# A change to a kernel

A Trainium2 kernel in raw Bass. Each change is traced through the code before it is run; then its result is given, and at the end why.

## The inputs

From the reference program:

~~~python
kernel_name = 'mk_decoder_preln_d1_seqx_r2_47ac77'
~~~

The reference program's inputs, by name, type and shape:

~~~text
x: float32 [16, 224, 512]
ctx_1024: float32 [16, 750, 512]
mask_1x1xSxS2_fk1: float32 [1, 1, 224, 750]
L0_attn_norm_w: float32 [512]
L0_attn_W_in: float32 [512, 2048]
L0_attn_conv_w: float32 [1024, 4]
L0_attn_conv_b: float32 [1024]
L0_attn_W_x: float32 [1024, 96]
L0_attn_W_dt: float32 [64, 1024]
L0_attn_b_dt: float32 [1024]
L0_attn_A_log: float32 [1024, 16]
L0_attn_D: float32 [1024]
L0_attn_W_out: float32 [1024, 512]
L0_xattn_Wq: float32 [512, 512]
L0_xattn_bq: float32 [512]
L0_xattn_Wk: float32 [512, 512]
L0_xattn_bk: float32 [512]
L0_xattn_Wv: float32 [512, 512]
L0_xattn_bv: float32 [512]
L0_xattn_Wo: float32 [512, 512]
L0_xattn_bo: float32 [512]
L0_ffn_w1: float32 [2048, 512]
L0_ffn_b1: float32 [2048]
L0_ffn_w2: float32 [512, 2048]
L0_ffn_b2: float32 [512]
~~~

## The kernel

This version passes the check below. Parts that the changes do not touch are left out, as marked.

~~~python
from contextlib import ExitStack
import numpy as np
import concourse.bass as bass
from concourse import mybir
P = 128
F32 = mybir.dt.float32
F32R = mybir.dt.float32r
ALU = mybir.AluOpType
ACT = mybir.ActivationFunctionType
AX_X = mybir.AxisListType.X
BANK = 512
EPS = 1e-5
NEG_INF_SCALE = -1e9
LOG1P_SMALL = 2.0 ** -8
class Memory:
    def __init__(self, nc, stack, prefix):
        self.nc, self.stack, self.prefix = nc, stack, prefix
    def sbuf(self, name, shape, dtype=F32):
        return self.stack.enter_context(self.nc.sbuf_tensor(self.prefix + name, shape, dtype))
# ... lines 20 to 22 left out
    def inside(self, name, shape, start, dtype=F32):
        return self.nc.alloc_sbuf_tensor_at(self.prefix + name, shape, dtype, offset=start)
# ... lines 25 to 33 left out
class Steps:
    def __init__(self, engine, sem):
        self.engine, self.sem, self.count = engine, sem, 0
    def after(self, instruction):
        instruction.then_inc(self.sem, 1)
        self.count += 1
    def settle(self):
        self.engine.wait_ge(self.sem, self.count)
class Shared:
    def __init__(self, mem, D, F):
        start = mem.arena("shared", [P, D // P, F])
        row = 4 * F
        def parts(name, first):
            return [mem.inside(f"{name}_{n}", [P, D // P, D], start + (first + r) * row, F32R)
                    for n, r in (("hi", 1), ("lo", 0))]
        self.w_in = [mem.inside(f"w_in{i}", [P, D // P, 2 * P], start + i * row // 2) for i in range(3)]
# ... lines 50 to 55 stand in the diff
    engine = steps.engine
    steps.after(engine.tensor_tensor(tmp, guess, guess, ALU.mult))
    steps.settle()
    steps.after(engine.tensor_tensor(tmp, tmp, value, ALU.mult))
    steps.settle()
    steps.after(engine.tensor_scalar(tmp, tmp, -0.5, 1.5, ALU.mult, ALU.add))
    steps.settle()
    return engine.tensor_tensor(out, tmp, guess, ALU.mult)
def mamba_phase(nc, t, x1_dram, bc_dram, du_dram, v_dram, mv1, wsum, shared):
    B, L, D = t["x"].shape
    TT = L // 2
    KD = D // P
    DI = t["W_out"].shape[0]
    M = DI // P
# ... lines 70 to 74 left out
    TAPS = t["conv_w"].shape[1]
    DA = 2
    RING = 8
    REPS = 3
    PAIRS = M // 2
    SLOTS = G4 * M
# ... lines 81 to 87 left out
    WINS = len(shared.w_in)
    KC = 125
    CHUNKS = t["ctxT"].shape[2] // KC
# ... lines 91 to 93 left out
    with ExitStack() as stack:
        mem = Memory(nc, stack, "a_")
# ... lines 96 to 104 left out
        ident = mem.sbuf("ident", [P, P])
# ... lines 106 to 119 left out
        hT = mem.sbuf("hT", [P, KD, L])
# ... lines 121 to 135 left out
        S = mem.semaphores(
            "weights", "w_out_in", "w_in0", "w_in1", "w_in2", "wk_in", "wv_in", "ctx0", "ctx1",
            "v_ps", "v", "v_out0", "v_out1",
            "xin0", "xin1", "xin2", "xin3", "xout0", "xout1", "xout2", "xout3", "piece", "bc_stored",
            "bc0", "bc1", "du_out", "rep0", "rep1", "rep2",
            "a_exp", "const", "log_small", "squares", "guess", "gain", "h", "res", "hT_ps", "hT", "x_ps", "z_ps",
# ... lines 142 to 158 left out
        def rows(buffer):
# ... lines 160 to 162 left out
        def tensor_program():
            freed = [None] * BANKS
            turn = [0]
            def take_bank(unit, sem, value):
# ... lines 167 to 192 left out
            def project(b, name, pair):
                pe.wait_ge(S["hT"], 2 * (b + 1))
                unit = in_unit(b, name, pair)
                pe.wait_ge(S[f"w_in{unit % WINS}"], 16 * (unit // WINS + 1))
# ... lines 197 to 259 left out
        def scalar_program():
            steps = Steps(act, S["act_step"])
            def decays(g):
# ... lines 263 to 269 left out
                for q in range(Q):
                    e = act.activation(rows(states[:, g % DA, :])[:, q, 1:ROW], rep[tile % REPS][:, j, 0, :], ACT.Exp,
                                       scale=a_neg[:, g % SLOTS, q:q + 1])
                e.then_inc(S["dA"], 1)
            def guess_rsqrt(b):
# ... lines 275 to 277 left out
                act.activation(guess[:], guess[:], ACT.Exp, scale=-0.5).then_inc(S["guess"], 1)
            def normalise(b):
# ... lines 280 to 282 left out
                for i in range(2):
                    act.activation(h[:, i, :], xt[b % XS][:, i, :], ACT.Identity, scale=rsqrt[:, 1, i:i + 1],
                                   bias=gain[:, 0, i:i + 1]).then_inc(S["h"], 1)
                act.wait_ge(S["h"], 2 * (b + 1))
                for i in range(2):
                    e = act.activation(xt[b % XS][:, i, :], xt[b % XS][:, i, :], ACT.Identity, scale=gain[:, 1, i:i + 1],
                                       bias=gain[:, 2, i:i + 1])
                e.then_inc(S["res"], 1)
            def keep_hT(b):
                if b:
                    act.wait_ge(S["z_ps"], PAIRS * b)
                for half in range(2):
                    act.wait_ge(S["hT_ps"], 2 * b + half + 1)
# ... lines 296 to 299 left out
                    e.then_inc(S["hT"], 1)
            def keep_v(b, c):
# ... lines 302 to 305 left out
                act.activation(v_out[n % 2][0:KC, :], work[0:KC, bank_of["v", b, c], :], ACT.Copy).then_inc(S["v"], 1)
            def last_tap(b, pair):
                bank = bank_of["x", b, pair]
                act.wait_ge(S["x_ps"], PAIRS * b + pair + 1)
                if b:
                    act.wait_ge(S["dt"], b)
                for j in range(2):
                    m = 2 * pair + j
                    tap = act.activation(conv[:, m, :], work[:, bank, j * L:(j + 1) * L], ACT.Identity,
                                         scale=conv_w[:, m, TAPS - 1:TAPS], bias=conv_b[:, m:m + 1])
                tap.then_inc(S["tap"], 1)
            def keep_z(b, pair):
                bank = bank_of["z", b, pair]
                act.wait_ge(S["z_ps"], PAIRS * b + pair + 1)
# ... lines 320 to 344 left out
            def softplus_parts(b, pair):
                n = PAIRS * b + pair
                cols = slice(2 * pair, 2 * pair + 2)
# ... lines 348 to 355 left out
                act.activation(view, conv[:, cols, :], ACT.Square, scale=3.0 ** -0.5,
                               bias=series_bias[:]).then_inc(S["square"], 1)
            def softplus_log(b, pair):
                n = PAIRS * b + pair
                cols = slice(2 * pair, 2 * pair + 2)
# ... lines 361 to 419 left out
        def vector_program():
# ... lines 421 to 445 left out
            def softplus_series(b, pair):
                cols = slice(2 * pair, 2 * pair + 2)
# ... lines 448 to 455 left out
            def scan_states(g):
# ... lines 457 to 461 left out
                dve.tensor_tensor_scan(state if g % G4 else whole, state, whole, 0.0, ALU.mult,
                                       ALU.add).then_inc(S["scan"], 1)
# ... lines 464 to 470 left out
            def add_y(turn_of):
# ... lines 472 to 475 left out
                dve.tensor_tensor(dst, dst, yps[:, 0:2 * L].rearrange("p (j l) -> p j l", j=2),
                                  ALU.add).then_inc(S["y"], 1)
            def add_residual(b, i):
                bank = bank_of["o", b, i]
                dve.wait_ge(S["o_ps"], 2 * b + i + 1)
                dve.wait_ge(S["res"], b + 1)
                dve.tensor_tensor(xt[b % XS][:, i, :], xt[b % XS][:, i, :], work[0:TT, bank, :],
                                  ALU.add).then_inc(S["sum"], 1)
# ... lines 484 to 487 left out
            def split_hi():
                dve.wait_ge(S["wk_in"], 16)
                dve.tensor_copy(shared.k[0][:], shared.raw_k[:]).then_inc(S["kv_hi"], 1)
# ... lines 491 to 522 left out
        def gpsimd_program():
            steps = Steps(pool, S["pool_step"])
            def squares_of(b):
# ... lines 526 to 530 left out
                pool.tensor_scalar(squares[:, 1, :], mv[:, :, 1], 1.0 + EPS, EPS * EPS, ALU.mult,
                                   ALU.add).then_inc(S["squares"], 1)
            def gains(b):
                pool.wait_ge(S["guess"], b + 1)
                pool.wait_ge(S["squares"], b + 1)
                if b:
                    pool.wait_ge(S["res"], b)
# ... lines 538 to 542 left out
            def inputs(g):
# ... lines 544 to 548 left out
                if g >= RING:
                    pool.wait_ge(S["y_ps"], (g - RING) // G4 + 1)
# ... lines 551 to 557 left out
            def softplus_sum(b):
                pool.wait_ge(S["part"], PAIRS * (b + 1))
                pool.wait_ge(S["log_part"], PAIRS * (b + 1))
                pool.tensor_tensor(dt, dt, conv[:], ALU.add).then_inc(S["dt"], 1)
# ... lines 562 to 566 left out
            def gate(b):
                pool.wait_ge(S["y"], PAIRS * (b + 1))
# ... lines 569 to 596 left out
        def sync_program():
# ... lines 598 to 636 left out
            def load_wk():
                for n in range(CHUNKS * B - 2, CHUNKS * B):
                    sp.wait_ge(S[f"v_out{n % 2}"], 16 * (n // 2 + 1))
                sp.dma_start(shared.raw_k[:], t["Wk"].rearrange("(k p) d -> p k d", p=P)).then_inc(S["wk_in"], 16)
            def load_w_in(b, name, pair):
                unit = in_unit(b, name, pair)
                if unit >= WINS:
                    before = unit - WINS
                    sp.wait_ge(S["z_ps" if before % 2 else "x_ps"], before // 2 + 1)
                first = 2 * pair * P + (DI if name == "z" else 0)
                sp.dma_start(w_in[unit % WINS][:],
                             t["W_in"].rearrange("(k p) m -> p k m", p=P)[:, :, first:first + 2 * P]
                             ).then_inc(S[f"w_in{unit % WINS}"], 16)
            def load_ctx(n):
                if n >= 2:
                    sp.wait_ge(S["v_ps"], 2 * (n - 1))
                b, first = n // (CHUNKS // 2), n % (CHUNKS // 2) * 2 * KC
# ... lines 654 to 656 left out
            def store_v(b, c):
                n = CHUNKS * b + c
                sp.wait_ge(S["v"], n + 1)
                sp.dma_start(v_dram[b, c * KC:(c + 1) * KC, :], v_out[n % 2][0:KC, :]).then_inc(S[f"v_out{n % 2}"], 16)
# ... lines 661 to 703 left out
def rstd_of_rows(act, steps, mem, S, mv, rstd):
    dve = steps.engine
    rows, tiles, _ = mv.shape
    var_eps, guess, tmp = (mem.sbuf(n, [rows, tiles]) for n in ("row_var", "row_guess", "row_tmp"))
    dve.tensor_scalar(var_eps[:], mv[:, :, 1], EPS, None, ALU.add).then_inc(S["row_var"], 1)
# ... lines 709 to 711 left out
    act.activation(guess[:], guess[:], ACT.Exp, scale=-0.5).then_inc(S["row_guess"], 1)
    dve.wait_ge(S["row_guess"], 1)
    newton_rsqrt(steps, rstd[:], guess[:], var_eps[:], tmp[:]).then_inc(S["rstd"], 1)
def attention_phase(nc, t, x1_dram, x2_dram, v_dram, mv_dram, mv1, mv2, shared):
    B, D, KEYS = t["ctxT"].shape
    L = x1_dram.shape[1]
    TT = L // 2
    KD = D // P
    HEADS = 16
    DH = D // HEADS
    GROUP = P // DH
    GROUPS = HEADS // GROUP
    SLOTS = HEADS
    KC = 125
    CHUNKS = KEYS // KC
    HALF = KEYS // 2
# ... lines 728 to 734 stand in the diff
    assert KC * CHUNKS == KEYS and CHUNKS % 2 == 0 and 2 * L <= BANK and HPAD <= BANK
    pe, act, dve, pool, sp = nc.tensor, nc.scalar, nc.vector, nc.gpsimd, nc.sync
    with ExitStack() as stack:
        mem = Memory(nc, stack, "b_")
        wk = shared.k
        wq = mem.sbuf("wq", [P, KD, D])
        wo = mem.sbuf("wo", [P, KD, D])
        bq = mem.sbuf("bq", [P, KD])
        bk = mem.sbuf("bk", [P, KD])
        bv = mem.sbuf("bv", [P, KD])
        bv_wide = mem.sbuf("bv_wide", [P, KD, TT])
        bo = mem.sbuf("bo", [P, D])
# ... lines 747 to 769 stand in the diff
        tps = mem.psum("tps", [P, 2, BANK])
        ups = mem.psum("ups", [P, 2, BANK])
# ... lines 772 to 790 stand in the diff
            def take_bank(unit, sem, value):
                bank = bank_of[unit] = count[0] % 2
                count[0] += 1
                if freed[bank] is not None:
                    pe.wait_ge(*freed[bank])
                freed[bank] = (S[sem], value)
                return bank
            def signal(unit, instruction):
                unit_of[unit] = unit_of.get("last", 0) + 1
                unit_of["last"] = unit_of[unit]
                instruction.then_inc(S["unit"], 1)
            def transpose_h(b, part):
                bank = take_bank(("hT", b, part), "hT", 2 * b + part + 1)
                pe.wait_ge(S["ln"], b + 1)
                for k2 in range(2):
                    for i in range(2):
                        mm = pe.transpose(ups[:, bank, k2 * L + i * TT:k2 * L + (i + 1) * TT],
                                          ln[:, i, (2 * part + k2) * P:(2 * part + k2 + 1) * P], ident[0:TT, 0:TT])
                signal(("hT", b, part), mm)
            def project_k(b, g, half):
                G = b * GROUPS + g
                bank = take_bank(("k", G, half), "k32", 2 * G + half + 1)
                pe.wait_ge(S["ctx_lo"], KD * (b + 1))
                cols = slice(half * HPAD, (half + 1) * HPAD)
                for n, (i, j) in enumerate(TERMS):
                    for k in range(KD):
                        mm = pe.matmul(ups[:, bank, 0:HPAD], wk[i][:, k, g * P:(g + 1) * P], ctx[j][:, k, cols],
                                       start=(n == 0 and k == 0), stop=(n == 2 and k == KD - 1))
                signal(("k", G, half), mm)
            def value_bias():
                bank = take_bank("bv", "bo", 1)
                pe.wait_ge(S["bv"], 1)
# ... lines 823 to 826 left out
                signal("bv", mm)
            def project_q(b, g):
                G = b * GROUPS + g
                bank = take_bank(("q", G, 0), "q32", G + 1)
                pe.wait_ge(S["hT"], 2 * (b + 1))
                if G == 0:
                    pe.wait_ge(S["wq_in"], 16)
                for k in range(KD):
                    mm = pe.matmul(ups[:, bank, 0:L], wq[:, k, g * P:(g + 1) * P], hT[:, k, :],
# ... lines 836 to 867 stand in the diff
                pe.wait_ge(S["rwide"], G + 1)
                for i in range(2):
                    mm = pe.matmul(ups[:, bank, i * TT:(i + 1) * TT], rwide[:, i].rearrange("p j d -> p (j d)"),
                                   ident[0:TT, 0:TT], start=True, stop=True)
                signal(("r", G, 0), mm)
            def weigh_v(b, g):
                G = b * GROUPS + g
                bank = take_bank(("pv", G, 0), "oT", G + 1)
                pe.wait_ge(S["pt_act"], 2 * GROUP * (G + 1))
                pe.wait_ge(S["pt_dve"], GROUP * (G + 1))
                pe.wait_ge(S[f"v{b % 2}"], 16 * (b // 2 + 1))
                for c in range(CHUNKS):
# ... lines 880 to 886 stand in the diff
                pe.wait_ge(S["oT"], GROUPS * (b + 1))
                for g in range(GROUPS):
                    mm = pe.matmul(ups[0:TT, bank, :], oT[b % 2][:, g, i * TT:(i + 1) * TT], wo[:, g, :],
                                   start=(g == 0), stop=(g == GROUPS - 1))
                signal(("o", b, i), mm)
# ... lines 892 to 927 stand in the diff
                if b:
                    act.wait_ge(S["unit"], unit_of["q", b * GROUPS - 1, 0])
                act.activation(hT[:, 2 * part:2 * part + 2, :],
                               ups[:, bank_of["hT", b, part], 0:2 * L].rearrange("p (k l) -> p k l", k=2),
                               ACT.Copy).then_inc(S["hT"], 1)
            def keep_k(G, half):
# ... lines 934 to 942 stand in the diff
                g = G % GROUPS
                act.wait_ge(S["unit"], unit_of["q", G, 0])
# ... lines 945 to 976 stand in the diff
                    act.wait_ge(S["oT"], G)
                act.activation(rb[:], ups[:, bank_of["r", G, 0], 0:L], ACT.Copy).then_inc(S["rb"], 1)
            def sign_w1(k):
# ... lines 980 to 1014 stand in the diff
                if b:
                    dve.wait_ge(S["unit"], unit_of["hT", b - 1, 1])
                else:
                    dve.wait_ge(S["rstd"], 1)
                for i in range(2):
                    e = dve.tensor_scalar(ln[:, i, :], xt[b % 2][:, i, :], mv1[:, 2 * b + i, 0:1],
                                          rstd[:, 2 * b + i:2 * b + i + 1], ALU.subtract, ALU.mult)
                e.then_inc(S["ln"], 1)
            def split_ctx(b, k):
                n = b * KD + k
                dve.wait_ge(S[f"raw{n % RAWS}"], 16 * (n // RAWS + 1))
                if b:
                    dve.wait_ge(S["unit"], unit_of["k", b * GROUPS - 1, 1])
                dve.tensor_copy(ctx[0][:, k, :], raw[n % RAWS][:]).then_inc(S["ctx_hi"], 1)
            def widen_bv():
                dve.tensor_copy(bv_wide[:], bv[:].unsqueeze(2).broadcast_to([P, KD, TT])).then_inc(S["bv"], 1)
            def fold_bv():
# ... lines 1032 to 1074 stand in the diff
                if G:
                    dve.wait_ge(S["unit"], unit_of["r", G - 1, 0])
                steps.after(dve.reciprocal(rsum[:], esum[:, :, g * GROUP:(g + 1) * GROUP]))
                steps.settle()
                for i in range(2):
                    e = dve.tensor_copy(rwide[:, i], rsum[:, i, :].unsqueeze(2).broadcast_to([TT, GROUP, DH]))
                e.then_inc(S["rwide"], 1)
            def scale_o(b, g):
                G = b * GROUPS + g
                dve.wait_ge(S["pv"], G + 1)
                dve.wait_ge(S["rb"], G + 1)
                if b >= 2:
                    dve.wait_ge(S["unit"], unit_of["o", b - 2, 1])
                dve.tensor_tensor(oT[b % 2][:, g, :], ups[:, bank_of["pv", G, 0], 0:L], rb[:],
                                  ALU.mult).then_inc(S["oT"], 1)
            def add_residual(b, i):
                dve.wait_ge(S["unit"], unit_of["o", b, i])
                dve.wait_ge(S["res"], b + 1)
                dve.tensor_tensor(xt[b % 2][:, i, :], xt[b % 2][:, i, :], ups[0:TT, bank_of["o", b, i], :],
                                  ALU.add).then_inc(S["x2"], 1)
            def row_stats(b):
                dve.wait_ge(S["x2"], 2 * (b + 1))
                if b:
                    dve.wait_ge(S["stats"], b)
                for i in range(2):
                    e = dve.bn_stats(stats[:, i, :], xt[b % 2][:, i, :])
                e.then_inc(S["x2_read"], 1)
                dve.wait_ge(S["x2_read"], b + 1)
                for i in range(2):
                    e = dve.bn_aggr(mv2[:, 2 * b + i, :], stats[:, i, :])
                e.then_inc(S["stats"], 1)
# ... lines 1106 to 1125 stand in the diff
                    at = slot - b * SLOTS
                    if at in (-8, -7):
                        split_ctx(b, 2 * (at + 8))
# ... lines 1129 to 1142 stand in the diff
                        add_residual(b, 0)
                    if at == SLOTS + 7:
                        add_residual(b, 1)
        def gpsimd_program():
            last = []
            def in_order():
                if last:
                    pool.wait_ge(*last.pop())
            def split_ctx(b, k):
                n = b * KD + k
                pool.wait_ge(S["ctx_hi"], n + 1)
                if b:
                    pool.wait_ge(S["unit"], unit_of["k", b * GROUPS - 1, 1])
                in_order()
                pool.tensor_tensor(ctx[1][:, k, :], raw[n % RAWS][:], ctx[0][:, k, :].bitcast(F32),
                                   ALU.subtract).then_inc(S["ctx_lo"], 1)
                last.append((S["ctx_lo"], n + 1))
            def add_bo(b):
                pool.wait_ge(S["ln"], b + 1)
                in_order()
                if b == 0:
                    pool.wait_ge(S["bo"], 1)
                for i in range(2):
                    e = pool.tensor_tensor(xt[b % 2][:, i, :], xt[b % 2][:, i, :], bo[0:TT, :], ALU.add)
                e.then_inc(S["res"], 1)
                last.append((S["res"], b + 1))
            for slot in slots:
                for b in range(B):
                    at = slot - b * SLOTS
                    if at in (-8, -7):
                        split_ctx(b, 2 * (at + 8))
                        split_ctx(b, 2 * (at + 8) + 1)
                    if at == -6:
                        add_bo(b)
        def sync_program():
            def load_x1(b):
                if b >= 2:
                    sp.wait_ge(S[f"xout{b % 2}"], 16 * (b // 2))
                    sp.wait_ge(S["x2_read"], b - 1)
                sp.dma_start(xt[b % 2][:], x1_dram[b].rearrange("(i p) d -> p i d", p=TT)).then_inc(S[f"xin{b % 2}"], 16)
            def load_ctx(b, k):
                n = b * KD + k
                if n >= RAWS:
                    sp.wait_ge(S["ctx_lo"], n - RAWS + 1)
                sp.dma_start(raw[n % RAWS][:, 0:KEYS],
                             t["ctxT"][b].rearrange("(k p) s -> p k s", p=P)[:, k, :]).then_inc(S[f"raw{n % RAWS}"], 16)
# ... lines 1189 to 1195 left out
            def load_v(b):
                if b >= 2:
                    sp.wait_ge(S["pv"], GROUPS * (b - 1))
                sp.dma_start(v[b % 2][:], v_dram[b].rearrange("(c p) d -> p c d", p=KC)).then_inc(S[f"v{b % 2}"], 16)
            def load_w1():
                sp.wait_ge(S["unit"], unit_of["k", B * GROUPS - 1, 1])
                sp.dma_start(shared.raw_1[:], t["w1T"].rearrange("(k p) f -> p k f", p=P)).then_inc(S["w1_in"], 16)
            sp.wait_ge(S["pads"], RAWS)
# ... lines 1204 to 1221 left out
        for tile in raw:
            dve.memset(tile[:, KEYS:KPAD], 0.0).then_inc(S["pads"], 1)
# ... lines 1224 to 1227 left out
        act.dma_start(bo[:], t["bo"].partition_broadcast(P)).then_inc(S["rows"], 16)
# ... lines 1229 to 1237 left out
def ffn_phase(nc, t, x2_dram, mv_dram, out, wsum, shared):
    B, L, D = x2_dram.shape
    TILES = 4
    T = TILES * P
    STEPS = B * L // T
    KD = D // P
    F = t["w1"].shape[0]
    FT = F // P
# ... lines 1246 to 1248 left out
    with ExitStack() as stack:
        mem = Memory(nc, stack, "c_")
        s1 = shared.s1
        place = mem.arena("w2", [P, FT, D])
# ... lines 1253 to 1255 left out
        ident = mem.sbuf("ident", [P, P])
# ... lines 1257 to 1264 left out
        ln = mem.sbuf("ln", [P, TILES, D])
        hT = [[mem.sbuf(f"hT{i}_{n}", [P, KD, T], F32R) for n in ("hi", "lo")] for i in range(2)]
# ... lines 1267 to 1269 left out
        tps = mem.psum("tps", [P, BANK])
        fps = mem.psum("fps", [P, 3, BANK])
        ops = mem.psum("ops", [P, TILES, BANK])
        S = mem.semaphores(
            "weights", *(f"w2_{a}" for a in range(KD)), "xin0", "xin1", "xin2", "xout0", "xout1", "xout2",
            "mv_in", "row_var", "row_log", "row_guess", "rstd", "alpha1", "const", "alpha2_ps", "alpha2", "sign",
            "ln", "res", "h_ps", "h_hi", "h_lo", "f_ps", "gelu", "g_hi", "g_lo", "o_ps", "o_tile", "prod", "sum",
            "dve_step")
# ... lines 1278 to 1283 left out
        def tensor_program():
# ... lines 1285 to 1290 left out
            def transpose_h(c, k):
                pe.wait_ge(S["ln"], c + 1)
# ... lines 1293 to 1338 left out
        def scalar_program():
# ... lines 1340 to 1344 left out
            def keep_h(c, k):
# ... lines 1346 to 1348 left out
                act.activation(hT[c % 2][0][:, k, :], tps[:, 0:T], ACT.Copy).then_inc(S["h_hi"], 1)
            def gelu(n):
# ... lines 1351 to 1354 left out
                act.activation(g32[n % 2][:], fps[:, n % 3, 0:T], ACT.Gelu, scale=alpha1[:, f:f + 1],
                               bias=b1[:, f:f + 1]).then_inc(S["gelu"], 1)
# ... lines 1357 to 1365 left out
        def vector_program(steps):
            dve.wait_ge(S["weights"], 16 * 3)
            dve.tensor_scalar(alpha1[:], wsum[:, 0:FT], 1.0 / D, None, ALU.mult).then_inc(S["alpha1"], 1)
            dve.tensor_reduce(alpha2[:], wsum[:, FT:].rearrange("p (r c) -> p r c", c=F // D), AX_X,
                              ALU.add).then_inc(S["const"], 1)
# ... lines 1371 to 1376 left out
            dve.tensor_copy(alpha2_row[:], tps[:, 0:D]).then_inc(S["alpha2"], 1)
            dve.wait_ge(S["alpha2"], 1)
            dve.wait_ge(S["rstd"], 1)
            def normalise(c):
# ... lines 1381 to 1387 left out
                e.then_inc(S["ln"], 1)
            def split_h(c, k):
                hi, lo = hT[c % 2]
                dve.wait_ge(S["h_hi"], c * KD + k + 1)
                dve.tensor_tensor(lo[:, k, :], tps[:, 0:T], hi[:, k, :].bitcast(F32), ALU.subtract).then_inc(S["h_lo"], 1)
# ... lines 1393 to 1416 left out
        def gpsimd_program():
            pool.wait_ge(S["weights"], 16 * 3)
            def add_b2(c):
                pool.wait_ge(S["ln"], c + 1)
                for i in range(TILES):
                    e = pool.tensor_tensor(xt[c % 3][:, i, :], xt[c % 3][:, i, :], b2[:], ALU.add)
                e.then_inc(S["res"], 1)
            def split_g(n):
                hi, lo = gT[n % (LAG + 1)]
                pool.wait_ge(S["g_hi"], n + 1)
                pool.tensor_tensor(lo[:], g32[n % 2][:], hi[:].bitcast(F32), ALU.subtract).then_inc(S["g_lo"], 1)
            def add_out(c):
                pool.wait_ge(S["res"], c + 1)
                for i in range(TILES):
                    m = c * TILES + i
                    pool.wait_ge(S["prod"], m + 1)
                    pool.tensor_tensor(xt[c % 3][:, i, :], xt[c % 3][:, i, :], prod[m % 2][:],
                                       ALU.add).then_inc(S["sum"], 1)
# ... lines 1435 to 1473 left out
def decoder_layer(nc, t, out):
    B, L, D = t["x"].shape
    TT = L // 2
    N = (t["W_x"].shape[1] - t["W_dt"].shape[0]) // 2
    F = t["w1"].shape[0]
# ... lines 1479 to 1484 left out
    with ExitStack() as stack:
        mem = Memory(nc, stack, "")
# ... lines 1487 to 1489 left out
        shared = Shared(mem, D, F)
# ... lines 1491 to 1493 left out
def kernel(**inputs):
# ... lines 1495 to 1508 left out
    arrays = {"x": i["x"], "ctxT": i["ctx_1024"].transpose(0, 2, 1), "mask": i["mask_1x1xSxS2_fk1"][0, 0],
              "ident": np.eye(P, dtype=np.float32), "fold": np.tile(np.eye(32, dtype=np.float32), (4, 1)), **mamba, **xattn, **ffn}
# ... lines 1511 to 1518 left out
~~~

## The check

Each version is built for the chip and then run in the instruction-level simulator with its race detector on. The run must end, and the outputs must be finite and agree with the reference within bounds. A version can fail by a data race, a semaphore race, a deadlock, NaN or inf, wrong values, a read of memory that it has not written, or a refusal by the build. The simulator fills memory that was never written with NaN and refuses most reads of bytes that still belong to an earlier tile.

## Change 1, to the kernel above

~~~diff
--- before.py
+++ after.py
@@ -50,6 +50,7 @@
         self.v_out = [mem.inside(f"v_out{i}", [P, D], start + (6 + i) * row // 4) for i in range(2)]
         self.wv = mem.inside("wv", [P, D // P, D], start + 2 * row)
         self.ctx = [mem.inside(f"ctx{i}", [P, D // P, D // 2], start + (6 + i) * row // 2) for i in range(2)]
+        self.spare = start + 2 * row
         self.raw_k, self.k = mem.inside("raw_k", [P, D // P, D], start), parts("wk", 0)
         self.raw_1, self.s1 = mem.inside("raw_w1", [P, D // P, F], start), mem.inside("s1", [P, D // P, F], start, F32R)
 def newton_rsqrt(steps, out, guess, value, tmp):
@@ -728,7 +729,6 @@
     HPAD = HALF + HALF % 2
     KPAD = 2 * HPAD
     PAIRS = CHUNKS // 2
-    RING = GROUP + 1
     RAWS = 4
     SCALE = float(DH) ** -0.5
     N_ALL = B * SLOTS
@@ -747,23 +747,22 @@
         ident = mem.sbuf("ident", [P, P])
         mask = mem.sbuf("mask", [TT, 2, KEYS])
         rstd = mem.sbuf("rstd", [TT, 2 * B])
-        raw = [mem.sbuf(f"raw{i}", [P, KPAD]) for i in range(RAWS)]
+        raw = [mem.inside(f"raw{i}", [P, KPAD], shared.spare + 4 * i * KPAD) for i in range(RAWS)]
         ctx = [mem.sbuf(f"ctx_{n}", [P, KD, KPAD], F32R) for n in ("hi", "lo")]
         k32 = [mem.sbuf(f"k32_{i}", [P, KPAD]) for i in range(2)]
         q32 = [mem.sbuf(f"q32_{i}", [P, L]) for i in range(2)]
-        k_stack = [mem.sbuf(f"k_stack{j}", [P, KPAD], F32R) for j in range(GROUP)]
-        q_stack = [mem.sbuf(f"q_stack{j}", [P, L], F32R) for j in range(GROUP)]
         v = [mem.sbuf(f"v{i}", [KC, CHUNKS, D]) for i in range(2)]
         xt = [mem.sbuf(f"xt{i}", [TT, 2, D]) for i in range(2)]
         ln = mem.sbuf("ln", [TT, 2, D])
         stats = mem.sbuf("stats", [TT, 2, 6])
         hT = mem.sbuf("hT", [P, KD, L])
-        sc = [mem.sbuf(f"sc{i}", [TT, 2, KEYS]) for i in range(2)]
-        nmax = mem.sbuf("nmax", [TT, 2, HEADS])
+        sc = [mem.sbuf(f"sc{i}", [TT, GROUP, KEYS]) for i in range(2)]
+        half_min = mem.sbuf("half_min", [TT, 2, GROUP])
+        nmax = mem.sbuf("nmax", [TT, 2, GROUP])
         esum = mem.sbuf("esum", [TT, 2, HEADS])
         rsum = mem.sbuf("rsum", [TT, 2, GROUP])
         rwide = mem.sbuf("rwide", [TT, 2, GROUP, DH])
-        pT = [mem.sbuf(f"pT{i}", [KC, CHUNKS, L]) for i in range(RING)]
+        pT = [mem.sbuf(f"pT{i}", [KC, 2, GROUP * CHUNKS, TT]) for i in range(2)]
         rb = mem.sbuf("rb", [P, L])
         oT = [mem.sbuf(f"oT{i}", [P, GROUPS, L]) for i in range(2)]
         sps = mem.psum("sps", [P, 4, BANK])
@@ -772,19 +771,19 @@
         S = mem.semaphores(
             "weights", "wq_in", "rows", "mask_in", "wo_in", "w1_in", *(f"raw{i}" for i in range(RAWS)),
             "xin0", "xin1", "xout0", "xout1", "pads", "row_var", "row_log", "row_guess", "rstd",
-            "ln", "res", "unit", "hT", "ctx_hi", "ctx_lo", "k32", "q32", "v0", "v1", "bv", "bo", "k_hi", "k_lo", "k_again",
-            "q_hi", "q_lo", "s_ps", "stacks", "bq", "mask", "ttr", "exp", "t_ps", "pt_act", "pt_dve",
+            "ln", "res", "unit", "hT", "ctx_hi", "ctx_lo", "k32", "q32", "v0", "v1", "bv", "bo",
+            "s_ps", "bq", "mask", "ttr", "nmax", "exp", "t_ps", "pt_act", "pt_dve",
             "rwide", "rb", "pv", "oT", "x2", "x2_read", "stats", "stats_out", "dve_step")
         TERMS = ((0, 0), (0, 1), (1, 0))
         slots = range(-13, B * SLOTS + SLOTS // 2 + 1)
         unit_of, bank_of = {}, {}
-        def heads_before(G):
-            return GROUP * (G - 1)
-        def quadrant(n, turn):
-            start = (n + turn) % GROUP * DH
-            return slice(start, start + DH)
         def pairs_of(tile):
             return tile // PAIRS, tile % PAIRS
+        def place(m, pair):
+            first = m % 2 * 2 * CHUNKS + 4 * pair
+            return pT[m // GROUP % 2][:, m // 2 % 2, first:first + 4, :]
+        def transposed(tile):
+            return tps[0:KC, tile % 2, 0:4 * TT].rearrange("p (c l) -> p c l", c=4)
         def tensor_program():
             freed = [None, None]
             count = [0]
@@ -836,32 +835,30 @@
                                    start=(k == 0), stop=(k == KD - 1))
                 signal(("q", G, 0), mm)
             def scores(n):
-                pe.wait_ge(S["k_hi"], n + 1)
-                pe.wait_ge(S["k_lo"], n + 1)
-                pe.wait_ge(S["k_again"], n + 1)
-                pe.wait_ge(S["q_hi"], n + 1)
-                pe.wait_ge(S["q_lo"], n + 1)
-                for i in range(2):
-                    if n:
-                        pe.wait_ge(S["ttr"], 2 * (n - 1) + i + 1)
-                    for half in range(2):
-                        mm = pe.matmul(sps[0:TT, 2 * i + half, 0:HPAD], q_stack[n % GROUP][:, i * TT:(i + 1) * TT],
-                                       k_stack[n % GROUP][:, half * HALF:half * HALF + HPAD], start=True, stop=True)
-                    mm.then_inc(S["s_ps"], 1)
-            def transpose_p(n, pair):
-                tile = n * PAIRS + pair
-                pe.wait_ge(S["exp"], 2 * (n + 1))
+                G, i, half = n // GROUP, n // 2 % 2, n % 2
+                pe.wait_ge(S["k32"], 2 * (G + 1))
+                pe.wait_ge(S["q32"], G + 1)
+                if n:
+                    pe.wait_ge(S["ttr"], GROUP * n)
+                for j in range(GROUP):
+                    rows = slice(j * DH, (j + 1) * DH)
+                    mm = pe.matmul(sps[0:TT, j, 0:HALF], q32[G % 2][rows, i * TT:(i + 1) * TT],
+                                   k32[G % 2][rows, half * HALF:(half + 1) * HALF], start=True, stop=True)
+                mm.then_inc(S["s_ps"], 1)
+            def transpose_p(m, pair):
+                tile = m * PAIRS + pair
+                pe.wait_ge(S["exp"], 2 * m + (1 if pair == 0 else 2))
                 if tile >= 2:
-                    m, before = pairs_of(tile - 2)
+                    n, before = pairs_of(tile - 2)
                     if before == 1:
-                        pe.wait_ge(S["pt_dve"], m + 1)
+                        pe.wait_ge(S["pt_dve"], n + 1)
                     else:
-                        pe.wait_ge(S["pt_act"], 2 * m + before // 2 + 1)
-                for c2 in range(2):
-                    c = 2 * pair + c2
-                    for i in range(2):
-                        mm = pe.transpose(tps[0:KC, tile % 2, c2 * L + i * TT:c2 * L + (i + 1) * TT],
-                                          sc[n % 2][:, i, c * KC:(c + 1) * KC], ident[0:TT, 0:TT])
+                        pe.wait_ge(S["pt_act"], 2 * n + before // 2 + 1)
+                for c in range(4):
+                    head, chunk = divmod(4 * pair + c, CHUNKS)
+                    mm = pe.transpose(tps[0:KC, tile % 2, c * TT:(c + 1) * TT],
+                                      sc[m // 2 % 2][:, 2 * (m % 2) + head, chunk * KC:(chunk + 1) * KC],
+                                      ident[0:TT, 0:TT])
                 mm.then_inc(S["t_ps"], 1)
             def spread_sums(G):
                 bank = take_bank(("r", G, 0), "rb", G + 1)
@@ -880,7 +877,7 @@
                     for j in range(GROUP):
                         mm = pe.matmul(ups[j * DH:(j + 1) * DH, bank, 0:L],
                                        v[b % 2][:, c, (g * GROUP + j) * DH:(g * GROUP + j + 1) * DH],
-                                       pT[(G * GROUP + j) % RING][:, c, :], start=(c == 0), stop=(c == CHUNKS - 1))
+                                       pT[G % 2][:, :, j * CHUNKS + c, :], start=(c == 0), stop=(c == CHUNKS - 1))
                 mm.then_inc(S["pv"], 1)
             def out_proj(b, i):
                 bank = take_bank(("o", b, i), "x2", 2 * b + i + 1)
@@ -892,36 +889,36 @@
             pe.wait_ge(S["weights"], 16 * 4)
             value_bias()
             for slot in slots:
-                before = 1 <= slot <= N_ALL
+                before = 2 <= slot <= N_ALL + 1
                 if 0 <= slot < N_ALL:
                     scores(slot)
                 if before:
-                    transpose_p(slot - 1, 0)
+                    transpose_p(slot - 2, 0)
                 for b in range(B):
                     at = slot - b * SLOTS
-                    if -6 <= at < -6 + SLOTS and (at + 6) % 4 == 0:
-                        project_k(b, (at + 6) // 4, 0)
-                    if -5 <= at < -5 + SLOTS and (at + 5) % 4 == 0:
-                        project_k(b, (at + 5) // 4, 1)
                     if -4 <= at < -4 + SLOTS and (at + 4) % 4 == 0:
-                        project_q(b, (at + 4) // 4)
-                    if 5 <= at < 5 + SLOTS and (at - 5) % 4 == 0:
-                        weigh_v(b, (at - 5) // 4)
+                        project_k(b, (at + 4) // 4, 0)
+                    if -3 <= at < -3 + SLOTS and (at + 3) % 4 == 0:
+                        project_k(b, (at + 3) // 4, 1)
+                    if -2 <= at < -2 + SLOTS and (at + 2) % 4 == 0:
+                        project_q(b, (at + 2) // 4)
+                    if 6 <= at < 6 + SLOTS and (at - 6) % 4 == 0:
+                        weigh_v(b, (at - 6) // 4)
                 if before:
-                    transpose_p(slot - 1, 1)
+                    transpose_p(slot - 2, 1)
                 for b in range(B):
                     at = slot - b * SLOTS
                     if at == -5:
                         transpose_h(b, 0)
                         transpose_h(b, 1)
-                    if 5 <= at < 5 + SLOTS and (at - 5) % 4 == 0:
-                        spread_sums(b * GROUPS + (at - 5) // 4)
+                    if 6 <= at < 6 + SLOTS and (at - 6) % 4 == 0:
+                        spread_sums(b * GROUPS + (at - 6) // 4)
                     if at == SLOTS + 4:
                         out_proj(b, 0)
                     if at == SLOTS + 7:
                         out_proj(b, 1)
                 if before:
-                    transpose_p(slot - 1, 2)
+                    transpose_p(slot - 2, 2)
         def scalar_program():
             def keep_hT(b, part):
                 act.wait_ge(S["unit"], unit_of["hT", b, part])
@@ -934,9 +931,7 @@
                 g = G % GROUPS
                 act.wait_ge(S["unit"], unit_of["k", G, half])
                 if G >= 2:
-                    act.wait_ge(S["k_lo"], heads_before(G))
-                    act.wait_ge(S["k_hi"], heads_before(G))
-                    act.wait_ge(S["k_again"], heads_before(G))
+                    act.wait_ge(S["s_ps"], GROUP * (G - 1))
                 act.activation(k32[G % 2][:, half * HPAD:(half + 1) * HPAD], ups[:, bank_of["k", G, half], 0:HPAD],
                                ACT.Identity, bias=bk[:, g:g + 1]).then_inc(S["k32"], 1)
             def keep_q(G):
@@ -945,32 +940,25 @@
                 if G == 0:
                     act.wait_ge(S["bq"], 1)
                 if G >= 2:
-                    act.wait_ge(S["q_lo"], heads_before(G))
+                    act.wait_ge(S["s_ps"], GROUP * (G - 1))
                 act.activation(q32[G % 2][:], ups[:, bank_of["q", G, 0], 0:L], ACT.Identity, bias=bq[:, g:g + 1],
                                scale=SCALE).then_inc(S["q32"], 1)
-            def stack_k_again(n):
-                G = n // GROUP
-                act.wait_ge(S["k32"], 2 * (G + 1))
-                if n >= GROUP:
-                    act.wait_ge(S["s_ps"], 2 * (n - GROUP + 1))
-                act.activation(k_stack[n % GROUP][quadrant(n, 2), :], k32[G % 2][quadrant(n, 0), :],
-                               ACT.Copy).then_inc(S["k_again"], 1)
-            def exponentials(n):
-                h = n % HEADS
-                for i in range(2):
-                    act.wait_ge(S["ttr"], 2 * n + i + 1)
-                    if n >= HEADS:
-                        act.wait_ge(S["rwide"], n // GROUP - GROUPS + 1)
-                    act.activation(sc[n % 2][:, i, :], sc[n % 2][:, i, :], ACT.Exp, scale=-1.0,
-                                   bias=nmax[:, i, h:h + 1], accum_out=esum[:, i, h:h + 1]).then_inc(S["exp"], 1)
-            def keep_pT(n, pair):
-                tile = n * PAIRS + pair
+            def exponentials(m):
+                G, block = m // GROUP, m // 2
+                act.wait_ge(S["nmax"], block + 1)
+                if G >= GROUPS:
+                    act.wait_ge(S["rwide"], G - GROUPS + 1)
+                for j in range(2 * (m % 2), 2 * (m % 2) + 2):
+                    head = G % GROUPS * GROUP + j
+                    act.activation(sc[block % 2][:, j, :], sc[block % 2][:, j, :], ACT.Exp, scale=-1.0,
+                                   bias=nmax[:, block % 2, j:j + 1],
+                                   accum_out=esum[:, block % 2, head:head + 1]).then_inc(S["exp"], 1)
+            def keep_pT(m, pair):
+                tile = m * PAIRS + pair
                 act.wait_ge(S["t_ps"], tile + 1)
-                if n >= RING:
-                    act.wait_ge(S["pv"], (n - RING) // GROUP + 1)
-                act.activation(pT[n % RING][:, 2 * pair:2 * pair + 2, :],
-                               tps[0:KC, tile % 2, 0:2 * L].rearrange("p (c l) -> p c l", c=2),
-                               ACT.Copy).then_inc(S["pt_act"], 1)
+                if m >= 2 * GROUP:
+                    act.wait_ge(S["pv"], m // GROUP - 1)
+                act.activation(place(m, pair), transposed(tile), ACT.Copy).then_inc(S["pt_act"], 1)
             def keep_sums(G):
                 act.wait_ge(S["unit"], unit_of["r", G, 0])
                 if G:
@@ -980,35 +968,31 @@
                 act.wait_ge(S["w1_in"], 16)
                 act.activation(shared.s1[:, k, :], shared.raw_1[:, k, :], ACT.Sign)
             for slot in slots:
-                before = 1 <= slot <= N_ALL
+                before = 2 <= slot <= N_ALL + 1
                 if slot == -6:
                     act.dma_start(mask[:], t["mask"].rearrange("(i p) k -> p i k", p=TT)).then_inc(S["mask_in"], 16)
-                    act.wait_ge(S["stacks"], 2 * GROUP)
                 if slot - N_ALL - 3 in range(KD):
                     sign_w1(slot - N_ALL - 3)
                 if before:
-                    keep_pT(slot - 1, 0)
-                if 0 <= slot < N_ALL:
-                    exponentials(slot)
+                    exponentials(slot - 2)
+                    keep_pT(slot - 2, 0)
                 for b in range(B):
                     at = slot - b * SLOTS
-                    if -6 <= at < -6 + SLOTS and (at + 6) % 4 == 0:
-                        keep_k(b * GROUPS + (at + 6) // 4, 0)
-                    if -5 <= at < -5 + SLOTS and (at + 5) % 4 == 0:
-                        keep_k(b * GROUPS + (at + 5) // 4, 1)
                     if -4 <= at < -4 + SLOTS and (at + 4) % 4 == 0:
-                        keep_q(b * GROUPS + (at + 4) // 4)
-                if 0 <= slot + 2 < N_ALL:
-                    stack_k_again(slot + 2)
+                        keep_k(b * GROUPS + (at + 4) // 4, 0)
+                    if -3 <= at < -3 + SLOTS and (at + 3) % 4 == 0:
+                        keep_k(b * GROUPS + (at + 3) // 4, 1)
+                    if -2 <= at < -2 + SLOTS and (at + 2) % 4 == 0:
+                        keep_q(b * GROUPS + (at + 2) // 4)
                 for b in range(B):
                     at = slot - b * SLOTS
                     if at == -5:
                         keep_hT(b, 0)
                         keep_hT(b, 1)
-                    if 5 <= at < 5 + SLOTS and (at - 5) % 4 == 0:
-                        keep_sums(b * GROUPS + (at - 5) // 4)
+                    if 6 <= at < 6 + SLOTS and (at - 6) % 4 == 0:
+                        keep_sums(b * GROUPS + (at - 6) // 4)
                 if before:
-                    keep_pT(slot - 1, 2)
+                    keep_pT(slot - 2, 2)
         def vector_program(steps):
             def normalise(b):
                 dve.wait_ge(S[f"xin{b % 2}"], 16 * (b // 2 + 1))
@@ -1032,43 +1016,31 @@
                 dve.wait_ge(S["unit"], unit_of["bv"])
                 dve.wait_ge(S["rows"], 16)
                 dve.tensor_tensor(bo[0:TT, :], bo[0:TT, :], ups[0:TT, bank_of["bv"], :], ALU.add).then_inc(S["bo"], 1)
-            def stack_head(n):
-                G = n // GROUP
-                ks, qs, k, q = k_stack[n % GROUP], q_stack[n % GROUP], k32[G % 2], q32[G % 2]
-                rows = quadrant(n, 0)
-                dve.wait_ge(S["k32"], 2 * (G + 1))
-                if n >= GROUP:
-                    dve.wait_ge(S["s_ps"], 2 * (n - GROUP + 1))
-                dve.tensor_copy(ks[rows, :], k[rows, :]).then_inc(S["k_hi"], 1)
-                dve.wait_ge(S["q32"], G + 1)
-                steps.after(dve.tensor_copy(qs[rows, :], q[rows, :]))
-                dve.tensor_copy(qs[quadrant(n, 1), :], q[rows, :]).then_inc(S["q_hi"], 1)
-                dve.wait_ge(S["k_hi"], n + 1)
-                dve.tensor_tensor(ks[quadrant(n, 1), :], k[rows, :], ks[rows, :].bitcast(F32),
-                                  ALU.subtract).then_inc(S["k_lo"], 1)
-                steps.settle()
-                dve.tensor_tensor(qs[quadrant(n, 2), :], q[rows, :], qs[rows, :].bitcast(F32),
-                                  ALU.subtract).then_inc(S["q_lo"], 1)
             def negate_and_mask(n):
-                h = n % HEADS
+                block, half = n // 2, n % 2
+                cols = slice(half * HALF, (half + 1) * HALF)
+                dve.wait_ge(S["s_ps"], n + 1)
                 if n == 0:
                     dve.wait_ge(S["mask"], 1)
-                if n >= 2:
-                    dve.wait_ge(S["t_ps"], (n - 1) * PAIRS)
-                for i in range(2):
-                    dve.wait_ge(S["s_ps"], 2 * n + i + 1)
+                if half == 0 and block:
+                    dve.wait_ge(S["nmax"], block)
+                if half == 0 and block >= 2:
+                    dve.wait_ge(S["t_ps"], 2 * PAIRS * (block - 1))
+                for j in range(GROUP):
                     dve.tensor_tensor_reduce(
-                        out=sc[n % 2][:, i, :].rearrange("p (a k) -> p a k", a=2),
-                        in0=sps[0:TT, 2 * i:2 * i + 2, 0:HALF],
-                        in1=mask[:, i, :].rearrange("p (a k) -> p a k", a=2), scale=-1.0, scalar=3.0e38,
-                        op0=ALU.add, op1=ALU.min, accum_out=nmax[:, i, h:h + 1]).then_inc(S["ttr"], 1)
-            def keep_pT(n):
-                tile = n * PAIRS + 1
+                        out=sc[block % 2][:, j, cols], in0=sps[0:TT, j, 0:HALF], in1=mask[:, block % 2, cols],
+                        scale=-1.0, scalar=3.0e38, op0=ALU.add, op1=ALU.min,
+                        accum_out=half_min[:, half, j:j + 1]).then_inc(S["ttr"], 1)
+                if half:
+                    dve.wait_ge(S["ttr"], GROUP * (n + 1))
+                    dve.tensor_tensor(nmax[:, block % 2, :], half_min[:, 0, :], half_min[:, 1, :],
+                                      ALU.min).then_inc(S["nmax"], 1)
+            def keep_pT(m):
+                tile = m * PAIRS + 1
                 dve.wait_ge(S["t_ps"], tile + 1)
-                if n >= RING:
-                    dve.wait_ge(S["pv"], (n - RING) // GROUP + 1)
-                dve.tensor_copy(pT[n % RING][:, 2:4, :],
-                                tps[0:KC, tile % 2, 0:2 * L].rearrange("p (c l) -> p c l", c=2)).then_inc(S["pt_dve"], 1)
+                if m >= 2 * GROUP:
+                    dve.wait_ge(S["pv"], m // GROUP - 1)
+                dve.tensor_copy(place(m, 1), transposed(tile)).then_inc(S["pt_dve"], 1)
             def invert_sums(b, g):
                 G = b * GROUPS + g
                 dve.wait_ge(S["exp"], 2 * GROUP * (G + 1))
@@ -1106,20 +1078,17 @@
             dve.wait_ge(S["weights"], 16 * 4)
             widen_bv()
             for slot in slots:
-                before = 1 <= slot <= N_ALL
+                before = 2 <= slot <= N_ALL + 1
                 if slot == -6:
                     fold_bv()
                     dve.tensor_scalar(bq[:], bq[:], SCALE, None, ALU.mult).then_inc(S["bq"], 1)
-                    for tile in (*k_stack, *q_stack):
-                        dve.memset(tile[:].bitcast(F32), 0.0).then_inc(S["stacks"], 1)
-                    dve.wait_ge(S["stacks"], 2 * GROUP)
                 if slot == -1:
                     dve.wait_ge(S["mask_in"], 16)
                     dve.tensor_scalar(mask[:], mask[:], NEG_INF_SCALE, None, ALU.mult).then_inc(S["mask"], 1)
                 for b in range(B):
                     at = slot - b * SLOTS
-                    if 6 <= at < 6 + SLOTS and (at - 6) % 4 == 0:
-                        scale_o(b, (at - 6) // 4)
+                    if 7 <= at < 7 + SLOTS and (at - 7) % 4 == 0:
+                        scale_o(b, (at - 7) // 4)
                 if 0 <= slot < N_ALL:
                     negate_and_mask(slot)
                 for b in range(B):
@@ -1129,14 +1098,12 @@
                         split_ctx(b, 2 * (at + 8) + 1)
                     if at == -6:
                         normalise(b)
-                    if 5 <= at < 5 + SLOTS and (at - 5) % 4 == 0:
-                        invert_sums(b, (at - 5) // 4)
+                    if 6 <= at < 6 + SLOTS and (at - 6) % 4 == 0:
+                        invert_sums(b, (at - 6) // 4)
                     if at == SLOTS + 8:
                         row_stats(b)
-                if 0 <= slot + 2 < N_ALL:
-                    stack_head(slot + 2)
                 if before:
-                    keep_pT(slot - 1)
+                    keep_pT(slot - 2)
                 for b in range(B):
                     at = slot - b * SLOTS
                     if at == SLOTS + 4:
~~~

### Trace

1. Hunks in order.
 - Shared: `self.spare = start + 2 * row`, the region of `wv` and `ctx`.
 - Constants: attention's `RING` goes.
 - Buffers: `raw` moves to `shared.spare`; `k_stack` and `q_stack` go; `sc`, `nmax` and `pT` are reshaped; `half_min` is new.
 - Semaphores: `k_hi`, `k_lo`, `k_again`, `q_hi`, `q_lo` and `stacks` go; `nmax` comes.
 - PE: `scores` uses plain fp32 operands, one head per bank of `sps`; `transpose_p` is re-indexed and runs two slots late; `project_k` moves from -6/-5 to -4/-3, `project_q` from -4 to -2, `weigh_v` and `spread_sums` from 5 to 6.
 - ACT: `keep_k`, `keep_q`, `exponentials` and `keep_pT` follow.
 - DVE: `stack_head` goes; `negate_and_mask` and `keep_pT` are rewritten; `scale_o` moves to 7 and `invert_sums` to 6. The DVE and GpSimd `split_ctx` slots (-8, -7) stay.

2. Sizes. `transpose_p` runs for pairs 0, 1, 2, so PAIRS = 3, CHUNKS = 6, KEYS = 750, HALF = 375, HPAD = 376, KPAD = 752. With `D` filling a 512-column bank, DH = 32, GROUP = 4, GROUPS = 4, KD = 4. `2 * L <= BANK` gives TT at most 128, so `4 * TT` fits one bank of `tps`.

3. Does `raw` overlap live bytes? Four tiles of 3008 bytes take 12032 bytes from row 2. With F = 2048 two rows are 16384 bytes. `wk` holds rows 1 and 0, so it is clear of them. `raw_1` covers all rows, but `load_w1` waits for the last `project_k`, which waited `ctx_lo` at `KD * B`, and the Pool op behind that is the last reader of `raw`. The boundary between the phases is in lines left out, so older `wv` readers cannot be checked here. The pads are still written by the memset and the rest by DMA.

4. Are the new matmul operands legal? `q32[...][rows, ...]` and `k32[...][rows, ...]` both start at partition 32j, and each row tile writes its own bank `sps[0:TT, j, ...]`. The Trainium skill's TensorE page allows starts 0/32/64/96, and its PSUM page forbids concurrent row tiles only within one bank. N = 375 fp32 fits. `k32` columns 0..749 are contiguous keys, so `half * HALF` indexes them correctly.

5. Scores protection. `scores(n)` waits `ttr >= 4n`, and DVE adds four per n. For n = 1 that is 4, after all reads of n = 0. `keep_k(G)` waits `s_ps >= 4(G-1)`; for G = 2 that is 4, covering scores 0..3 of group 0. Both hold.

6. Softmax buffers. The odd half waits `ttr >= 4(n+1)` before combining `half_min`. The next block waits `nmax >= block` before overwriting it. At block 2, `t_ps >= 6` covers tiles 0..5, hence m = 0 and 1, all readers of `sc[0]`, and through `exp` the readers of `nmax[:, 0]`. `pT` index: m = 3, pair 2 gives first = 12 + 8 = 20, ending at 24 = GROUP * CHUNKS. `keep_pT(8)` waits `pv >= 1`. These close.

7. Which waits tie the unchanged slots to the moved projections? DVE's `split_ctx(b, k)` has `if b: dve.wait_ge(S["unit"], unit_of["k", b * GROUPS - 1, 1])`. For b = 1 that names unit ("k", 3, 1). Its DVE slot is at = -8, so slot 8. Before the change that projection came at `-5 + 12` = slot 7. Now `-3 <= at` and `(at + 3) // 4 == 3` give slot 9. DVE at slot 8 thus waits for PE work of slot 9. That alone need not block, provided PE can get there without later DVE work.

8. DVE in slot 8, in order:
 - no `scale_o` (slots 7 and 11 only);
 - `negate_and_mask(8)`, which brings `ttr` to 36;
 - `split_ctx(1, 0)`, waiting for unit ("k", 3, 1);
 - only after it, `if before: keep_pT(slot - 2)`, that is `keep_pT(6)`, which raises `pt_dve` to 7.
 Until the wait is met, `pt_dve` stays at 6, left by `keep_pT(5)` in slot 7.

9. PE in slot 8:
 - `scores(8)` needs `ttr >= 32`, met.
 - `transpose_p(6, 0)` is tile 18; tile 16 is (5, 1), needing `pt_dve >= 6`, met.
 - `project_k(0, 3, 0)` is issued.
 - `transpose_p(6, 1)` is tile 19; tile 17 is (5, 2), an ACT copy from slot 7, met.
 - `transpose_p(6, 2)` is tile 20; tile 18 needs `pt_act >= 13`, from ACT's `keep_pT(6, 0)`, met.
 PE goes on to slot 9.

10. PE in slot 9: `scores(9)` needs `ttr >= 36`, met by step 8. Next comes `transpose_p(7, 0)`, tile 21. `pairs_of(19)` is (6, 1), so `before == 1` and the line is `pe.wait_ge(S["pt_dve"], n + 1)` with n = 6: it needs 7. The value is 6. `project_k(0, 3, 1)` stands behind this transpose in the same slot, so its unit increment is never reached.

11. Can another engine break this? `pt_dve` is raised only in DVE's `keep_pT`. Unit ("k", 3, 1) is signalled only by PE's `signal`, and the semaphore is a count, so an earlier unit cannot satisfy it: no other unit is issued between. GpSimd's `split_ctx(1, 0)` waits for `ctx_hi` and the same unit, so it stalls too. ACT gives no relief. The cycle is DVE `split_ctx(1, 0)` -> PE `project_k(0, 3, 1)` -> PE `transpose_p(7, 0)` -> DVE `keep_pT(6)` -> DVE `split_ctx(1, 0)`. Each engine takes its stream in order, so timing does not matter. It needs only B of at least 2, which the `b % 2` buffers and `b >= 2` branches imply.

12. Remaining places. `keep_hT(1, 0)` at slot 11 waits for unit ("q", 3, 0), now slot 10, earlier on PE: fine. The `ups` alternation at slot 6 is q, pv, r; the k of slot 8 needs `oT` from `scale_o` at slot 7, which needs `rb` from ACT slot 6: fine. `out_proj(0, 0)` at slot 20 needs `oT` 4, from slot 19: fine. Space: `sc` grows by 12000 bytes and `pT` by 72L, while `raw` and `k_stack` free 24064 and `q_stack` 16L; at L = 256 the net is about +2.2 KB, and the total cannot be formed.

13. Weighing. No data race, illegal operand or unwritten read shows in the printed lines. The circular wait of steps 7 to 11 holds on every schedule and is met at slot 8 of the attention phase, before any output. The forecast is that the run stops there with DVE and PE waiting on each other.

Verdict before the run: it deadlocks (chance of passing: 4 in 100).

### Result

The version deadlocked.

~~~text
DeadlockException: Deadlock detected!
simulate(): machine quiescent with 15 timeline(s) still parked — deadlock:
  Core 0: DVE waits for PE, PE waits for DVE.
  Core 0: DVE is stuck at I-32197 (TensorCopy, kernel.py:1012): b_unit (Sem121) is 14 and must be >= 15. PE I-18068 (Matmult, kernel.py:816) would add 1, but comes 16 instructions after I-18051, where PE is stuck; 306 more instructions would add to it.
  Core 0: PE is stuck at I-18051 (Matmult, kernel.py:859): b_pt_dve (Sem139) is 6 and must be >= 7. DVE I-32202 (TensorCopy, kernel.py:1043) would add 1, but comes 3 instructions after I-32197, where DVE is stuck; 249 more instructions would add to it.
  Core 0: PL is stuck at I-35760 (EventSemaphore, just before kernel.py:1124): b_ctx_hi (Sem123) is 4 and must be >= 5. DVE I-32197 (TensorCopy, kernel.py:1012) would add 1, but DVE is stuck at it; 59 more instructions woul
~~~

## Trying a fix

Steps 7 to 11 found this fault. DVE's `split_ctx(1, 0)` holds `b_unit` at 14 short of 15, the count of `("k", 3, 1)`; PE's transpose holds `b_pt_dve` at 6 short of 7. `b_ctx_hi` at 4 is the Pool follower; its text is cut.

~~~diff
--- before.py
+++ after.py
@@ -1094,7 +1094,7 @@
                 for b in range(B):
                     at = slot - b * SLOTS
-                    if at in (-8, -7):
-                        split_ctx(b, 2 * (at + 8))
-                        split_ctx(b, 2 * (at + 8) + 1)
+                    if at in (-7, -6):
+                        split_ctx(b, 2 * (at + 7))
+                        split_ctx(b, 2 * (at + 7) + 1)
                     if at == -6:
                         normalise(b)
@@ -1137,7 +1137,7 @@
                 for b in range(B):
                     at = slot - b * SLOTS
-                    if at in (-8, -7):
-                        split_ctx(b, 2 * (at + 8))
-                        split_ctx(b, 2 * (at + 8) + 1)
+                    if at in (-7, -6):
+                        split_ctx(b, 2 * (at + 7))
+                        split_ctx(b, 2 * (at + 7) + 1)
                     if at == -6:
                         add_bo(b)
~~~

`split_ctx(1, 0)` now follows `keep_pT(6)`, so PE can issue `("k", 3, 1)` in slot 9. All four splits still precede `normalise(b)` and `add_bo(b)`, as the left-out SP order may need, and `project_k(b, 0, 0)` waits until slot -4. No buffer or count changes. Left-out loads, the phase boundary behind `shared.spare`, and races that the early stop hid remain the risk. Chance of passing: 86 in 100.

The patched version deadlocked.

~~~text
DeadlockException: Deadlock detected!
simulate(): machine quiescent with 15 timeline(s) still parked — deadlock:
  Core 0: DVE waits for ACT, ACT waits for PE, PE waits for DVE.
  Core 0: DVE is stuck at I-32289 (TensorTensor, kernel.py:1060): b_rb (Sem141) is 2 and must be >= 3. ACT I-28857 (Activation, kernel.py:966) would add 1, but comes 1 instruction after I-28856, where ACT is stuck; 61 more instructions would add to 
~~~

### A second try, on top of the first

The split wait no longer stops the run; a fault hidden behind it shows. DVE's `scale_o` lacks `b_rb` 3, the sum of G = 2; ACT stands just before that copy, in `keep_sums(2)`; the message is cut there. In slot 14 PE's `for b` loop calls `weigh_v(0, 2)` for b = 0, then `project_q(1, 0)` for b = 1, then `spread_sums(2)`. Two banks alternate, so `("r", 2, 0)` takes the bank of `("pv", 2, 0)` and waits for `oT` 3. `scale_o(0, 2)` supplies that only after `rb` 3, which needs the same sum. The changed slots, -2 and 6, set this off; slot 18 repeats it. A repair must put every projection before `weigh_v`, leaving product and sum adjacent, as they already are within one batch. A second `b` loop does so without moving another stage.

~~~diff
--- before.py
+++ after.py
@@ -903,4 +903,6 @@
                     if -2 <= at < -2 + SLOTS and (at + 2) % 4 == 0:
                         project_q(b, (at + 2) // 4)
+                for b in range(B):
+                    at = slot - b * SLOTS
                     if 6 <= at < 6 + SLOTS and (at - 6) % 4 == 0:
                         weigh_v(b, (at - 6) // 4)
~~~

Slot 14 now issues q, pv, r: r waits for `q32` 5, which ACT raises in the same slot before `keep_sums(2)`. Slot 18 closes likewise, and the output projections of slots 20 and 23 take banks already released. `bank_of` and `unit_of` are rebuilt by the same order, and no count changes. Left-out loads and a race or value fault not yet reached remain the risk. Chance of passing: 85 in 100.

The patched version passed the check.

The run confirms both edits together in the simulator; the patched version was not run on a chip. The patch cures both cycles, adds no wait, and gives up one slot of the split's lead. Try 2's "must put every projection before" is too strong: another slot for q would do. Its "already released" fails at slot 23: that bank waits for `oT` 5, from `scale_o(1, 0)` in slot 23. Try 1's SP order was a guess.

## Why change 1 failed

For the first cycle the rule is that an engine may wait only for work that none of its own later instructions has to release. In the original kernel the projection at slot 7 preceded the split at slot 8.

The second fault has a rule of its own: with two banks in turn, neither the unit that the product's release depends on nor any unit issued between the product and that unit may need the product's bank. `spread_sums` feeds `rb`, and `scale_o` needs `rb` before it raises `oT`. Exactly one unit between the two puts them on one bank; with more, one of those between already needs the product's bank and stands in front of the sum. Before the change, the q projection of batch 1 fell in slots 12 and 16 and the first batch's `weigh_v` in 13 and 17, so nothing came between product and sum.

Both rules come from the code and the messages: each stream is in order and the increments cannot be reached. The second message is cut before PE's own line, so that PE stands at the bank wait of `spread_sums(2)` follows from the code and from its first line, which names ACT waiting for PE and PE for DVE. A chip would hang too (not run): the Trainium skill's hang page lists unsatisfiable semaphore waits as a cause.

The trace in hindsight. The trace's forecast was right, and steps 7 to 11 decided it. The unit count, which the trace left unnumbered, agrees with its claim that no unit lies between. One detail of step 8 is false: `scale_o` does not run in slots 7 and 11 only, since for b = 0 its condition also holds in slots 15 and 19. None of these is slot 8, so the step's conclusion stands.

Step 12 followed the `ups` alternation at slot 6, where one batch is at work, and not at slot 14, where two are. The first try's forecast named left-out loads, the phase boundary and hidden races as the risk, but not a second cycle, and its run met this one.

Steps 2 and 3 took D = 512 and F = 2048; step 3 also left the phase boundary open, since its lines are left out. Step 11 inferred B of at least 2, and the stall on a second-batch split settles that. The patched version's pass supports the `raw` placement and the row-tile scores in the simulator only.

To carry over. When a software-pipelined schedule shifts one engine's work by some slots, recompute the slot of every unchanged cross-engine wait on that work. Check that its producer does not come after an instruction needing something the waiting engine issues only later. Then replay any rotation of shared banks in a slot where two batches overlap, since the batch loop can put a unit between two that have to stay adjacent.
